# A change to a kernel

A Trainium2 kernel in raw Bass. Each change is traced through the code before it is run; then its result is given, and at the end why.

## The inputs

From the reference program:

~~~python
kernel_name = 'mk_flamingo_gated_d1_seqx_r2_091c78'
~~~

The reference program's inputs, by name, type and shape:

~~~text
x: float32 [16, 256, 512]
ctx_1024: float32 [16, 256, 512]
g_xattn: float32 [1]
g_ffn: float32 [1]
L0_xattn_Wq: float32 [512, 512]
L0_xattn_Wk: float32 [512, 512]
L0_xattn_Wv: float32 [512, 512]
L0_xattn_Wo: float32 [512, 512]
L0_xattn_bo: float32 [512]
L0_ffn_router_w: float32 [512, 8]
L0_ffn_w_gate: float32 [8, 512, 256]
L0_ffn_w_up: float32 [8, 512, 256]
L0_ffn_w_down: float32 [8, 256, 512]
L0_ffn_ws_gate: float32 [512, 512]
L0_ffn_ws_up: float32 [512, 512]
L0_ffn_ws_down: float32 [512, 512]
~~~

## The kernel

This version passes the check below. Parts that the changes do not touch are left out, as marked.

~~~python
from contextlib import ExitStack
from typing import Callable, NamedTuple
import concourse.bass as bass
from concourse import mybir
F32 = mybir.dt.float32
F32R = mybir.dt.float32r
F16 = mybir.dt.float16
BF16 = mybir.dt.bfloat16
I32 = mybir.dt.int32
ALU = mybir.AluOpType
ACT = mybir.ActivationFunctionType
AX = mybir.AxisListType
P = 128
B, S, D = 16, 256, 512
H = 16
DH = D // H
C = D // P
# ... lines 18 to 21 left out
E, F, TOP = 8, 256, 6
NE = E + 2
NEG = -3.0e38
BLK = 512
BT = BLK // P
FC = F // P
RSQRT_MAGIC = float(0x5F3759DF)
DMA = 16
# ... lines 30 to 41 left out
def wait(eng, sem, value):
    if not isinstance(value, int) or value > 0:
        eng.wait_ge(sem, value)
# ... lines 45 to 77 left out
def gated_block(nc, x, ctx_t, g_xattn, g_ffn, wq_t, wk_t, wv_t, wo_t, bo, router, w_gate, w_up, w_down, out):
    with ExitStack() as ctx:
# ... lines 80 to 89 left out
        with nc.Block() as block:
            @block.sync
            def _(sp):
# ... lines 93 to 95 left out
            def _(pool):
# ... lines 97 to 99 left out
            def _(act):
# ... lines 101 to 103 left out
            def _(dve):
# ... lines 105 to 107 left out
            def _(pe):
                first.tensor(pe)
                second.tensor(pe)
def attention(nc, ctx, memory, x, ctx_t, g_xattn, g_ffn, wq_t, wk_t, wv_t, wo_t, bo, x1, x1_stored, ident, gates, tanh_gates):
    def sb(name, shape, dt=F32):
        return memory.enter_context(nc.sbuf_tensor(name, shape, dt))
    def psum(name, shape):
        return memory.enter_context(nc.psum_tensor(name, shape, F32))
    def sem(name):
        return ctx.enter_context(nc.semaphore(name))
# ... lines 118 to 142 left out
    Y_LATE = 2
# ... lines 144 to 160 left out
    stacked = [[sem(f"stacked{i}_{j}") for j in range(JH)] for i in range(2)]
# ... lines 162 to 188 left out
    def lagging(i, s, lag):
        back = s < lag
# ... lines 191 to 210 left out
    def build(start):
# ... lines 212 to 261 left out
        def gpsimd(pool):
# ... lines 263 to 275 left out
            def context_lo(n):
                pool.wait_ge(c_hi_made, n.times(1, 1))
                pool.tensor_tensor(c_lo[:], c_in[:], c_hi[:].bitcast(F32), ALU.subtract).then_inc(c_lo_made, 1)
            def run(i):
                n, o, ln = i + 1, i + -1, i + 2
                for s in range(H):
                    if s in V_SPLIT and has(i, 1):
                        t, parts = V_SPLIT.index(s), v_parts[n.parity()]
                        pool.wait_ge(v2_made, n.times(T, t + 1))
                        pool.tensor_tensor(parts[:, t, 2, :], v_rest[:], parts[:, t, 1, :], ALU.subtract).then_inc(v3_made, 1)
                    if s == C_SLOT and has(i, 2):
                        context_lo(ln)
                    if s == RES_SLOT and has(i, -1):
                        pool.wait_ge(res_loaded, o.times(DMA, DMA))
                        for t in range(T):
                            pool.tensor_tensor(x_res[:, t, :], x_res[:, t, :], bias[:], ALU.add).then_inc(res_made, 1)
# ... lines 292 to 378 left out
        def vector(dve):
            NORM_STEPS = 2 * T + 2
            PER_GROUP = 2
            def statistics(ln):
# ... lines 383 to 391 left out
                dve.tensor_scalar(var_eps[:], mv[:, :, 1], EPS, None, ALU.add).then_inc(norm_chain, 1)
# ... lines 393 to 397 left out
                dve.tensor_scalar(rstd[:].bitcast(I32), shifted[:], -1.0, RSQRT_MAGIC, ALU.mult,
                                  ALU.add).then_inc(guess_made, 1)
            def normalise(ln):
                dve.wait_ge(rstd_made, ln.times(1, 1))
                for t in range(T):
                    dve.tensor_scalar(x_in[:, t, :], x_in[:, t, :], mv[:, t, 0:1], rstd[:, t:t + 1],
                                      ALU.subtract, ALU.mult).then_inc(xn_made, 1)
            statistics(At(0, 2, 0))
            def weights_lo(n):
                dve.wait_ge(w_hi_made, n + 1)
                part = (slice(None), RAW_ORDER[n // 2], slice(None), slice((n % 2) * HD, (n % 2 + 1) * HD))
                dve.tensor_tensor(w_lo[part], raw[n], w_hi[part].bitcast(F32), ALU.subtract).then_inc(w_lo_made, 1)
# ... lines 410 to 413 left out
            def rows_lo(t, b, made):
                part = slice(t * P, (t + 1) * P)
                dve.tensor_tensor(t_lo[:, :, part], bank[b][:].rearrange("p (c t) -> p c t", c=C),
                                  t_hi[:, :, part].bitcast(F32), ALU.subtract).then_inc(made, 1)
            def close_group(b, g):
# ... lines 419 to 424 left out
                dve.tensor_reduce(y_sum[:], y_ps[g % 2][:].rearrange("p t h x d -> p (t h) d x"), AX.X,
                                  ALU.add).then_inc(group_chain, 1)
                dve.wait_ge(group_chain, b.times(steps, first + PER_GROUP))
                part, at = (b.parity(), g * P) if g < 2 else (Y_LATE, (g - 2) * P)
# ... lines 429 to 432 left out
            def residual(o, t):
                dve.wait_ge(o_done, o.times(T, t + 1))
                dve.wait_ge(res_made, o.times(T, t + 1))
                dve.scalar_tensor_tensor(out=x_res[:, t, :], in0=bank[t][:], scalar=tanh_gates[:, 0:1],
                                         in1=x_res[:, t, :], op0=ALU.mult, op1=ALU.add).then_inc(x1_made, 1)
            def run(i):
                n, o, ln = i + 1, i + -1, i + 2
                for s in range(H):
# ... lines 441 to 451 left out
                    if has(i, 1):
                        if s in V_EVAC:
# ... lines 454 to 456 left out
                            dve.tensor_tensor(v_rest[:], bank[t][:], v_parts[n.parity()][:, t, 0, :],
                                              ALU.subtract).then_inc(v_rest_made, 1)
# ... lines 459 to 462 left out
                        for slots, hi, lo, hi_made, made in ((Q_EVAC, q_hi, q_lo, q_hi_made, q_lo_made),
                                                             (K_EVAC, k_hi, k_lo, k_hi_made, k_lo_made)):
                            if s in slots:
# ... lines 466 to 468 left out
                                dve.tensor_tensor(lo[:, part, :], bank[u][:].rearrange("p (m t) -> p m t", m=PAIR),
                                                  hi[:, part, :].bitcast(F32), ALU.subtract).then_inc(made, 1)
# ... lines 471 to 477 left out
                    if (bh := lagging(i, s, TR_LAG)):
                        b, h = bh
                        dve.wait_ge(pt_hi_made, b.times(H, h + 1))
                        dve.tensor_tensor(pt_lo[h % 2][:], pt_ps[h % 2][:, 0:3 * P], pt_hi[h % 2][:],
                                          ALU.subtract).then_inc(pt_lo_made, 1)
# ... lines 483 to 495 left out
        def tensor(pe):
# ... lines 497 to 513 left out
            def rows(hi, lo, part=slice(0, S)):
# ... lines 515 to 517 left out
            def split(mat, first, halves=2):
                wait(pe, w_lo_made, 2 * RAW_ORDER.index(mat) + halves if first else 0)
# ... lines 520 to 524 left out
            def units(i, s):
# ... lines 526 to 568 left out
                if has(i, -1):
# ... lines 570 to 580 left out
                    for t in range(T):
                        if s in O_SLOTS[t]:
# ... lines 583 to 586 left out
                            elif half == 0 and has(i, 1):
                                pe.wait_ge(v_rest_made, n.times(T, T))
                            ins = three_pass(bank[t][:], rows(t_hi, t_lo, tile(t)), weight(WO), HALF_CHUNKS[half])
                            if half == 1:
                                ins.then_inc(o_done, 1)
            def run(i):
                for s in range(H):
# ... lines 594 to 603 left out
                    if (bh := lagging(i, s, PV_LAG)):
# ... lines 605 to 612 left out
                        for t, blocks in ((0, ((0, 0),)), (1, ((1, 0), (2, 1)))):
                            for k, (blk, key) in enumerate(blocks):
                                last = k == len(blocks) - 1
                                dst = y_ps[g % 2][:, t, hg]
                                pe.matmul(dst, pt_hi[h % 2][:, tile(blk)], v[:, key, 0:2, col], start=(k == 0), stop=False)
                                pe.matmul(dst[:, 1], pt_hi[h % 2][:, tile(blk)], v[:, key, 2, col], start=False, stop=False)
                                ins = pe.matmul(dst, pt_lo[h % 2][:, tile(blk)], v[:, key, 0:2, col], start=False, stop=last)
# ... lines 620 to 631 left out
def experts(nc, ctx, x1, x1_stored, router, w_gate, w_up, w_down, out, ident, tanh_gates):
    def sb(name, shape, dt=F32):
        return ctx.enter_context(nc.sbuf_tensor(name, shape, dt))
    def sem(name):
        return ctx.enter_context(nc.semaphore(name))
    QUARTERS, GROUPS = 4, 2
    BLOCKS = QUARTERS * GROUPS
    TILES = GROUPS * BT
    STAGES = QUARTERS * NE
    GATE, UP, DOWN = range(3)
    CH, FH = C // 2, F // 2
    A11, A12, S1, S2, S3, S4, A22 = range(7)
    B11, B21, T1, B22, T2, T3, T4 = range(7)
    PARTS = 7
    ALPHA, BETA, GAMMA, DELTA = range(4)
    PRODUCTS = ((A11, B11, ALPHA), (S2, T2, BETA), (A12, B21, ALPHA), (S1, T1, GAMMA),
                (S3, T3, DELTA), (S4, B22, GAMMA), (A22, T4, DELTA))
    P1, P6, P2, P5, P7, P3, P4 = range(1, 8)
    LAST_USE = {B11: P1, T2: P6, B21: P2, T1: P5, T3: P7, B22: P3, T4: P4}
    C11, C21, C12, C22 = range(4)
    U2, V, SUM22, SUM12, SUM21 = range(1, 6)
    SUMS = 5
    HIDDEN = (C11, C21, C22, C12)
    GATED = (C22, C12, C21)
    ops_hi = sb("ops_hi", [P, 2, PARTS, CH, FH], F32R)
    x_rows = sb("x_rows", [P, BT, D])
    r_w, r_parts = sb("router_w", [P, C, E]), sb("r_parts", [P, C, 2, E], F32R)
    before = sb("before", [P, E, E])
# ... lines 660 to 663 left out
    top, total, inverse = sb("top", [P, TILES]), sb("total", [P, TILES]), sb("inverse", [P, TILES])
    shift, weights, share = sb("shift", [P, TILES, E]), sb("weights", [P, TILES, E]), sb("share", [P, TILES, E])
    sb("space0", [P, 24])
    acc = [sb("acc0", [P, BT, D])]
    ops_lo = sb("ops_lo", [P, 2, PARTS, CH, FH], F32R)
    g_raw, u_raw = sb("g_raw", [P, C, F]), sb("u_raw", [P, C, F])
    rank, logit = sb("rank", [P, TILES, E]), sb("logit", [P, TILES, E])
    scale = sb("scale", [P, QUARTERS, TILES, NE])
    sb("space1", [P, 64])
    acc.append(sb("acc1", [P, BT, D]))
    hidden = sb("hidden", [P, 4, BLK])
    d_raw = sb("d_raw", [P, FC, D])
    w_sums = sb("w_sums", [P, 4, CH, FH])
    d_hi, d_lo = ([sb(f"d_{n}{i}", [P, FC, D], F32R) for i in range(2)] for n in ("hi", "lo"))
# ... lines 678 to 690 stand in the diff
    raw_loaded = [sem(f"e_raw_loaded{i}") for i in range(3)]
    r_loaded = sem("r_loaded")
    x1_loaded = [sem(f"x1_loaded{i}") for i in range(BLOCKS)]
    acc_loaded = [sem(f"acc_loaded{i}") for i in range(TILES)]
    stored = [sem(f"stored{i}") for i in range(TILES)]
    e_rstd_made, e_offset_made, e_pool_passed = sem("e_rstd_made"), sem("e_offset_made"), sem("e_pool_passed")
    before_set, before_made, e_pool_chain = sem("before_set"), sem("before_made"), sem("e_pool_chain")
    w_sum_made, x_sum_made, gated_made = sem("w_sum_made"), sem("x_sum_made"), sem("gated_made")
# ... lines 699 to 705 stand in the diff
    shift_made, scale_made, shared_set = sem("shift_made"), sem("scale_made"), sem("shared_set")
    product_done, ring_done = sem("product_done"), sem("ring_done")
    x1_v = x1.rearrange("(k t p) d -> k p t d", p=P, t=BT)
    out_v = out.rearrange("(k t p) d -> k p t d", p=P, t=BT)
    g_v = w_gate.rearrange("e (c p) f -> e p c f", p=P)
# ... lines 711 to 718 stand in the diff
        return m % NE == NE - 1
    def following(m):
# ... lines 721 to 740 stand in the diff
        return dn_ps[USE[use] % RING]
    def after(*use):
# ... lines 743 to 754 stand in the diff
        raw = raws[which]
        if part == W_A:
            return raw[:, :, 0:FH].rearrange("p (a c) f -> p a c f", a=2)
        if part == W_B:
            return raw[:, CH:, FH:].unsqueeze(1)
# ... lines 760 to 764 left out
    def load_acc(sp, q, t):
        sp.dma_start(acc[t // BT][:, t % BT, :], x1_v[GROUPS * q + t // BT][:, t % BT, :]).then_inc(acc_loaded[t], DMA)
    def weights_hi(act, j, parts):
        m, which = j // 2, j % 2
        for part in parts:
            if part == W_A:
                act.wait_ge(raw_loaded[which], DMA * (m + 1))
                wait(act, product_done, PARTS * (j - 1))
                act.copy(ops_hi[:, which, W_PARTS[W_A]], w_source(which, W_A)).then_inc(ops_hi_made, 1)
            elif part == W_C1:
# ... lines 775 to 778 left out
    def weights_lo(dve, j, part):
        which, part_of = j % 2, W_PARTS[part]
        dve.wait_ge(ops_hi_made, 3 * j + (1, 2, 2, 3)[part])
        dve.tensor_tensor(ops_lo[:, which, part_of], w_source(which, part), ops_hi[:, which, part_of].bitcast(F32),
                          ALU.subtract).then_inc(ops_lo_made, 1)
    def weights_sums(pool, j):
        which = j % 2
        raw = raws[which]
        a11, a12, a21, a22 = raw[:, :CH, :FH], raw[:, CH:, :FH], raw[:, :CH, FH:], raw[:, CH:, FH:]
        pool.wait_ge(raw_loaded[which], DMA * (j // 2 + 1))
        wait(pool, ops_lo_made, 4 * (j - 1) + W_C2 + 1)
        pool.tensor_tensor(w_sums[:, 0], a21, a22, ALU.add).then_inc(w_sum_made, 1)
        pool.tensor_tensor(w_sums[:, 2], a11, a21, ALU.subtract).then_inc(w_sum_made, 1)
        pool.wait_ge(w_sum_made, 4 * j + 1)
        pool.tensor_tensor(w_sums[:, 1], w_sums[:, 0], a11, ALU.subtract).then_inc(w_sum_made, 1)
        pool.wait_ge(w_sum_made, 4 * j + 3)
        pool.tensor_tensor(w_sums[:, 3], a12, w_sums[:, 1], ALU.subtract).then_inc(w_sum_made, 1)
    def down_hi(act, m):
        act.wait_ge(raw_loaded[DOWN], DMA * (m + 1))
        if m >= 2:
            act.wait_ge(ring_done, after("down", m - 2, TILES - 1))
        act.copy(d_hi[m % 2][:], d_raw[:]).then_inc(d_hi_made, 1)
    def down_lo(dve, m):
        dve.wait_ge(d_hi_made, m + 1)
        dve.tensor_tensor(d_lo[m % 2][:], d_raw[:], d_hi[m % 2][:].bitcast(F32), ALU.subtract).then_inc(d_lo_made, 1)
    NORM_STEPS, NEWTON = 2 * BT + 2, 12
    def statistics(dve, k):
        at, s = NORM_STEPS * k, k % 2
# ... lines 807 to 809 left out
        dve.wait_ge(e_norm_chain, at + BT)
# ... lines 811 to 813 left out
        dve.wait_ge(e_norm_chain, at + 2 * BT)
        dve.tensor_scalar(var_eps[:, s], mv[:, s, :, 1], EPS, None, ALU.add).then_inc(e_norm_chain, 1)
        dve.wait_ge(e_norm_chain, at + 2 * BT + 1)
# ... lines 817 to 819 left out
        dve.wait_ge(e_norm_chain, at + 2 * BT + 2)
        dve.tensor_scalar(rstd[:, s].bitcast(I32), shifted[:, s], -1.0, RSQRT_MAGIC, ALU.mult,
                          ALU.add).then_inc(e_guess_made, 1)
# ... lines 823 to 836 left out
    def start_sync(sp):
        sp.wait_ge(x1_stored, GROUPS * BLK // S * DMA)
        for k in range(GROUPS):
# ... lines 840 to 843 left out
    def start_scalar(act):
        for k in range(GROUPS):
# ... lines 846 to 850 left out
    def start_vector(dve):
        for k in range(GROUPS):
# ... lines 853 to 857 left out
        dve.tensor_tensor(r_parts[:, :, 1, :], r_w[:], r_parts[:, :, 0, :].bitcast(F32), ALU.subtract).then_inc(r_lo_made, 1)
    def start_gpsimd(pool):
        pool.memset(before[:], 1.0).then_inc(before_set, 1)
        pool.wait_ge(before_set, 1)
        pool.affine_select(out=before[:], in_=before[:], compare_op=ALU.is_gt, fill=0.0, base=0,
                           pattern=[[1, E], [-1, E]], channel_multiplier=0).then_inc(before_made, 1)
        for k in range(GROUPS):
            inverse_std(pool, k)
# ... lines 866 to 871 stand in the diff
        load_raw(sp, GATE, 1)
        for m in range(STAGES):
            q, e, n = m // NE, m % NE, following(m)
            if n is not None and e == LOAD_AT[1]:
                sp.wait_ge(ring_done, after("rows", n, BT - 1))
                load_rows(sp, GROUPS * n + 1)
            if m + 1 < STAGES:
                sp.wait_ge(ops_lo_made, 4 * (2 * m + 2))
                load_raw(sp, UP, (m + 1) % NE)
                sp.wait_ge(d_lo_made, m + 1)
                load_raw(sp, DOWN, (m + 1) % NE)
            if n is not None and e == LOAD_AT[0]:
                if q == 0:
                    sp.wait_ge(x1_stored, B * DMA)
                sp.wait_ge(ring_done, after("rows", q, TILES - 1))
                load_rows(sp, GROUPS * n)
# ... lines 888 to 951 stand in the diff
        def copy_first(j):
            act.wait_ge(product_done, PARTS * j + P1)
            act.copy(first[:], gu_ps[ALPHA][:]).then_inc(first_made, 1)
        def silu_first(m):
            act.wait_ge(product_done, PARTS * 2 * m + P2)
            act.activation(gated[:, C11, :], gu_ps[ALPHA][:], ACT.Silu).then_inc(silu_made, 1)
        def silu(m, blk):
            act.wait_ge(sum_made, SUMS * 2 * m + (SUM22, SUM12, SUM21)[GATED.index(blk)])
            act.activation(gated[:, blk, :], gated[:, blk, :], ACT.Silu).then_inc(silu_made, 1)
        def hidden_hi(m, blk):
            if blk == C11:
                act.wait_ge(h11_made, m + 1)
            else:
                act.wait_ge(gated_made, 3 * m + GATED.index(blk) + 1)
            if m and blk in (C11, C21):
                act.wait_ge(ring_done, after("down", m - 1, BT - 1))
            elif m:
                act.wait_ge(ring_done, after("down", m - 1, TILES - 1))
            act.copy(h_hi[:, blk, :], hidden[:, blk, :]).then_inc(h_hi_made, 1)
# ... lines 971 to 984 stand in the diff
            silu_first(m)
            silu(m, C22)
            silu(m, C12)
# ... lines 988 to 1036 stand in the diff
        def link(q, step, ins):
            ins.then_inc(route_chain, 1)
            dve.wait_ge(route_chain, ROUTE_STEPS * q + step)
        wide = [P, TILES, E]
        def largest(q):
            dve.wait_ge(ring_done, after("back", q, 0))
            both = ring("back", q, 0)[:, 0:TILES * 2 * E].rearrange("p (t x e) -> p t e x", t=TILES, x=2)
            dve.tensor_reduce(logit[:], both, AX.X, ALU.add).then_inc(ring_read, 1)
            dve.wait_ge(ring_read, after("back", q, 0))
            link(q, 1, dve.tensor_reduce(top[:], logit[:], AX.X, ALU.max))
            dve.tensor_tensor(shift[:], logit[:], top[:].unsqueeze(2).to_broadcast(wide), ALU.subtract).then_inc(shift_made, 1)
        def shares(q):
            dve.wait_ge(exp_made, q + 1)
            link(q, 2, dve.tensor_reduce(total[:], weights[:], AX.X, ALU.add))
            link(q, 3, dve.reciprocal(inverse[:], total[:]))
            link(q, 4, dve.tensor_tensor(share[:], weights[:], inverse[:].unsqueeze(2).to_broadcast(wide), ALU.mult))
        def route(q):
            mine, others = share[:].unsqueeze(3).to_broadcast(pairs_shape), share[:].unsqueeze(2).to_broadcast(pairs_shape)
            link(q, 5, dve.tensor_tensor(ahead, others, mine, ALU.is_gt))
            link(q, 6, dve.tensor_tensor(equal, others, mine, ALU.is_equal))
            link(q, 7, dve.tensor_tensor(equal, equal, before[:].unsqueeze(1).to_broadcast(pairs_shape), ALU.mult))
            link(q, 8, dve.tensor_tensor(ahead, ahead, equal, ALU.add))
            link(q, 9, dve.tensor_reduce(rank[:], ahead, AX.X, ALU.add))
            link(q, 10, dve.scalar_tensor_tensor(out=rank[:], in0=rank[:], scalar=TOP - 0.5, in1=share[:],
                                                 op0=ALU.is_lt, op1=ALU.mult))
            link(q, 11, dve.tensor_scalar(scale[:, q, :, 0:E], rank[:], tanh_gates[:, 1:2], None, ALU.mult))
        def target(j, blk):
            return (hidden if j % 2 == UP else gated)[:, blk, :]
        def second_sum(j):
            dve.wait_ge(product_done, PARTS * j + P6)
            dve.wait_ge(first_made, j + 1)
            dve.tensor_tensor(second[:], gu_ps[BETA][:], first[:], ALU.add).then_inc(sum_made, 1)
        def third_sum(j):
            dve.wait_ge(product_done, PARTS * j + P5)
            dve.wait_ge(sum_made, SUMS * j + U2)
            dve.tensor_tensor(target(j, C22), gu_ps[GAMMA][:], second[:], ALU.add).then_inc(sum_made, 1)
        def sum_22(j):
            dve.wait_ge(product_done, PARTS * j + P7)
            dve.wait_ge(sum_made, SUMS * j + V)
            dve.tensor_tensor(target(j, C22), gu_ps[DELTA][:], target(j, C22), ALU.add).then_inc(sum_made, 1)
        def sum_12(j):
            dve.wait_ge(product_done, PARTS * j + P3)
            dve.tensor_tensor(target(j, C12), gu_ps[GAMMA][:], second[:], ALU.add).then_inc(sum_made, 1)
        def sum_21(j):
            dve.wait_ge(product_done, PARTS * j + P4)
            dve.tensor_tensor(target(j, C21), gu_ps[DELTA][:], second[:], ALU.add).then_inc(sum_made, 1)
        def hidden_first(m):
            dve.wait_ge(product_done, PARTS * (2 * m + 1) + P2)
            dve.wait_ge(silu_made, 4 * m + 1)
            dve.tensor_tensor(hidden[:, C11, :], gu_ps[ALPHA][:], gated[:, C11, :], ALU.mult).then_inc(h11_made, 1)
        def hidden_lo(m, blk):
            dve.wait_ge(h_hi_made, 4 * m + HIDDEN.index(blk) + 1)
            dve.tensor_tensor(h_lo[:, blk, :], hidden[:, blk, :], h_hi[:, blk, :].bitcast(F32),
                              ALU.subtract).then_inc(h_lo_made, 1)
        def add(m, t):
            q, e = m // NE, m % NE
            part = acc[t // BT][:, t % BT, :]
            if e == 0:
                dve.wait_ge(acc_loaded[t], DMA * (q + 1))
            else:
                dve.wait_ge(ring_read, after("down", m - 1, t))
            dve.wait_ge(ring_done, after("down", m, t))
            dve.scalar_tensor_tensor(out=part, in0=ring("down", m, t)[:], scalar=scale[:, q, t, e:e + 1], in1=part,
                                     op0=ALU.mult, op1=ALU.add).then_inc(ring_read, 1)
        for q in range(QUARTERS):
            ins = dve.tensor_copy(scale[:, q, :, E:], tanh_gates[:, 1:2].unsqueeze(2).to_broadcast([P, TILES, NE - E]))
# ... lines 1103 to 1115 stand in the diff
            q, e, n = m // NE, m % NE, following(m)
            prepares, more = n is not None and closes(m), m + 1 < STAGES
            gate, up = 2 * m, 2 * m + 1
            for g in range(GROUPS):
                if n is not None and e == ROWS_AT[g]:
                    for t in range(BT):
# ... lines 1122 to 1128 stand in the diff
                weights_lo(dve, up, W_A)
            third_sum(gate)
            if late:
                weights_lo(dve, up, W_C1)
            sum_22(gate)
            if late:
                weights_lo(dve, up, W_C2)
            down_lo(dve, m)
            sum_12(gate)
            sum_21(gate)
# ... lines 1139 to 1207 stand in the diff
        def rows(q, t):
            dst = ring("rows", q, t)
            pe.wait_ge(e_xn_made, TILES * q + t + 1)
            wait(pe, ring_read, free("rows", q, t))
            for c in range(C):
                ins = pe.transpose(dst[:, c * P:(c + 1) * P],
                                   rows_in(GROUPS * q + t // BT)[:, t % BT, c * P:(c + 1) * P], ident[:])
            ins.then_inc(ring_done, 1)
        def logits(q, g):
            dst = ring("logits", q, g)[0:2 * E, :]
# ... lines 1218 to 1224 stand in the diff
                    for i, part in enumerate((xo_lo, xo_hi)):
                        ins = pe.matmul(dst, r_parts[:, chunk + c].rearrange("p x e -> p (x e)"), part[:, b, c, :],
                                        start=(b == B11 and c == 0 and i == 0),
                                        stop=(b == terms[-1][0] and c == CH - 1 and i == 1))
            ins.then_inc(ring_done, 1)
        def back(q):
            dst = ring("back", q, 0)
            pe.wait_ge(ring_read, after("logits", q, GROUPS - 1))
            for t in range(TILES):
                ins = pe.transpose(dst[:, t * 2 * E:(t + 1) * 2 * E], logits_t[:, t * P:(t + 1) * P], ident[0:2 * E, 0:2 * E])
            ins.then_inc(ring_done, 1)
        def product(j, k):
            a, b, bank = PRODUCTS[k]
            which = j % 2
            begins = bank not in [p[2] for p in PRODUCTS[:k]]
            for c in range(CH):
                for i, (x, y) in enumerate(PASSES):
                    ins = pe.matmul(gu_ps[bank][:], ops[x][:, which, a, c, :], xo[y][:, b, c, :],
                                    start=(begins and c == 0 and i == 0), stop=(c == CH - 1 and i == len(PASSES) - 1), skip_group_check=True)
            ins.then_inc(product_done, 1)
# ... lines 1245 to 1278 stand in the diff
                pe.wait_ge(d_lo_made, m + 1)
            pe.wait_ge(h_lo_made, 4 * m + 2 * (g + 1))
            for t in range(BT):
                use = "down", m, BT * g + t
                wait(pe, ring_read, free(*use))
                for f in range(FC):
                    for i, (x, y) in enumerate(PASSES):
                        ins = pe.matmul(ring(*use)[:], h[x][:, FC * g + f, t * P:(t + 1) * P], (d_hi, d_lo)[y][m % 2][:, f, :],
                                        start=(f == 0 and i == 0), stop=(f == FC - 1 and i == len(PASSES) - 1))
# ... lines 1288 to 1295 stand in the diff
                if n is not None and e == ROWS_AT[g]:
                    for t in range(BT):
# ... lines 1298 to 1315 stand in the diff
    import concourse.bacc as bacc
    from concourse.bass_utils import run_bass_kernel_spmd
    a = {k: np.asarray(v) for k, v in inputs.items()}
    lay = np.ascontiguousarray
# ... lines 1320 to 1322 left out
    arrays = {
# ... lines 1324 to 1330 left out
        "wo_t": lay(a["L0_xattn_Wo"].T),
        "bo": a["L0_xattn_bo"],
        "router": a["L0_ffn_router_w"],
        "w_gate": with_shared(a["L0_ffn_w_gate"], a["L0_ffn_ws_gate"], 1),
# ... lines 1335 to 1341 stand in the diff
    result = run_bass_kernel_spmd(nc, [{f"in_{k}": v for k, v in arrays.items()}], core_ids=[0])
    return result.results[0]["out_0"].reshape(B, S, D)
~~~

## The check

Each version is built for the chip and then run in the instruction-level simulator with its race detector on. The run must end, and the outputs must be finite and agree with the reference within bounds. A version can fail by a data race, a semaphore race, a deadlock, NaN or inf, wrong values, a read of memory that it has not written, or a refusal by the build. The simulator fills memory that was never written with NaN and refuses most reads of bytes that still belong to an earlier tile.

## Change 1, to the kernel above

~~~diff
--- before.py
+++ after.py
@@ -678,13 +678,13 @@
     logits_t = sb("logits_t", [2 * E, GROUPS * BLK])
     xo_hi, xo_lo = sb("xo_hi", [P, PARTS, CH, BLK], F32R), sb("xo_lo", [P, PARTS, CH, BLK], F32R)
     x_t = sb("x_t", [P, GROUPS, C, BLK])
-    t_sum = sb("t_sum", [P, CH, BLK])
+    t_sum = [sb(f"t_sum{i}", [P, CH, BLK]) for i in range(3)]
     gated = sb("gated", [P, 4, BLK])
     h_hi, h_lo = sb("h_hi", [P, 4, BLK], F32R), sb("h_lo", [P, 4, BLK], F32R)
     first, second = sb("first", [P, BLK]), sb("second", [P, BLK])
     pairs_shape = [P, TILES, E, E]
-    ahead = t_sum[:, 0, :].rearrange("p (t a b) -> p t a b", t=TILES, a=E)
-    equal = t_sum[:, 1, :].rearrange("p (t a b) -> p t a b", t=TILES, a=E)
+    ahead = t_sum[0][:, 0, :].rearrange("p (t a b) -> p t a b", t=TILES, a=E)
+    equal = t_sum[0][:, 1, :].rearrange("p (t a b) -> p t a b", t=TILES, a=E)
     gu_ps = [ctx.enter_context(nc.psum_tensor(f"gate_up{i}", [P, BLK], F32)) for i in range(4)]
     RING = 4
     dn_ps = [ctx.enter_context(nc.psum_tensor(f"down{i}", [P, D], F32)) for i in range(RING)]
@@ -699,7 +699,8 @@
     e_xn_made, ops_hi_made, d_hi_made, r_hi_made = sem("e_xn_made"), sem("ops_hi_made"), sem("d_hi_made"), sem("r_hi_made")
     xo_hi_made, first_made, silu_made, h_hi_made = sem("xo_hi_made"), sem("first_made"), sem("silu_made"), sem("h_hi_made")
     exp_made = sem("exp_made")
-    ops_lo_made, d_lo_made, r_lo_made, xo_lo_made = sem("ops_lo_made"), sem("d_lo_made"), sem("r_lo_made"), sem("xo_lo_made")
+    ops_lo_made, d_lo_made, r_lo_made = sem("ops_lo_made"), sem("d_lo_made"), sem("r_lo_made")
+    xo_lo_made, xo_lo_pooled = sem("xo_lo_made"), sem("xo_lo_pooled")
     sum_made, h11_made, h_lo_made = sem("sum_made"), sem("h11_made"), sem("h_lo_made")
     ring_read = sem("ring_read")
     e_guess_made, e_norm_chain, route_chain = sem("e_guess_made"), sem("e_norm_chain"), sem("route_chain")
@@ -711,8 +712,8 @@
     u_v = w_up.rearrange("e (c p) f -> e p c f", p=P)
     d_v = w_down.rearrange("e (f p) d -> e p f d", p=P)
     raws = (g_raw, u_raw, d_raw)
-    ROWS_AT = (7, 9)
-    LOAD_AT, STATS_AT, NORM_AT = (4, 7), (5, 7), (6, 8)
+    ROWS_AT = (6, 8)
+    LOAD_AT, STATS_AT, NORM_AT = (3, 6), (4, 6), (5, 7)
     def opens(m):
         return m % NE == 0
     def closes(m):
@@ -721,20 +722,21 @@
         q = m // NE + 1
         return q if q < QUARTERS else None
     def ring_uses():
-        order = [("rows", 0, t) for t in range(TILES)] + [("logits", 0, g) for g in range(GROUPS)]
+        order = [("rows", 0, t) for t in range(TILES)]
         for m in range(STAGES):
             q, n = m // NE, following(m)
             for g in range(GROUPS):
                 if n is not None and m % NE == ROWS_AT[g]:
                     order += [("rows", n, BT * g + t) for t in range(BT)]
             if opens(m):
+                order += [("logits", q, g) for g in range(GROUPS)]
+            if m:
+                order += [("down", m - 1, t) for t in range(BT)]
+            if opens(m):
                 order.append(("back", q, 0))
-            else:
-                order += [("down", m - 1, t) for t in range(TILES)]
-            if closes(m):
-                order += [("down", m, t) for t in range(TILES)]
-                if n is not None:
-                    order += [("logits", n, g) for g in range(GROUPS)]
+            if m:
+                order += [("down", m - 1, t) for t in range(BT, TILES)]
+        order += [("down", STAGES - 1, t) for t in range(TILES)]
         return {use: k for k, use in enumerate(order)}
     USE = ring_uses()
     def ring(*use):
@@ -743,12 +745,22 @@
         return USE[use] + 1
     def free(*use):
         return USE[use] + 1 - RING
+    def x_lo_by(eng, q, b):
+        eng.wait_ge(xo_hi_made, PARTS * q + XO.index(b) + 1)
+        eng.tensor_tensor(xo_lo[:, b], X_SOURCE[b], xo_hi[:, b].bitcast(F32),
+                          ALU.subtract).then_inc(xo_lo_pooled if b in ON_POOL else xo_lo_made, 1)
+    def wait_x_lo(eng, q, b):
+        mine = [x for x in XO if (x in ON_POOL) == (b in ON_POOL)]
+        eng.wait_ge(xo_lo_pooled if b in ON_POOL else xo_lo_made, len(mine) * q + mine.index(b) + 1)
     def rows_in(k):
         return hidden if k == 1 else x_rows
     def x_half(b):
         return x_t[:, b // 2, CH * (b % 2):CH * (b % 2 + 1), :]
     X11, X21, X12, X22 = range(4)
-    X_SOURCE = {B11: x_half(X11), B21: x_half(X21), T1: t_sum[:], B22: x_half(X22), T2: x_half(X11), T3: x_half(X12), T4: x_half(X21)}
+    X_SOURCE = {B11: x_half(X11), B21: x_half(X21), T1: t_sum[0][:], B22: x_half(X22), T2: t_sum[1][:], T3: x_half(X12), T4: t_sum[2][:]}
+    XO = (B11, T2, B21, T1, T3, B22, T4)
+    ON_POOL = (T1, B22, T4)
+    X_SUMS = (T1, T2, T3, T4)
     W_PARTS = (slice(A11, A12 + 1), slice(S1, S2 + 1), slice(S3, S4 + 1), slice(A22, A22 + 1))
     W_A, W_C1, W_C2, W_B = range(4)
     def w_source(which, part):
@@ -866,6 +878,11 @@
         for j in range(2):
             weights_sums(pool, j)
     def sync(sp):
+        LATE = 4
+        def store(q, t):
+            sp.wait_ge(ring_read, after("down", NE * q + NE - 1, t))
+            sp.dma_start(out_v[GROUPS * q + t // BT][:, t % BT, :],
+                         acc[t // BT][:, t % BT, :]).then_inc(stored[t], DMA)
         for t in range(TILES):
             load_acc(sp, 0, t)
         sp.wait_ge(ops_lo_made, 4)
@@ -888,64 +905,61 @@
             if m + 2 < STAGES:
                 sp.wait_ge(ops_lo_made, 4 * (2 * m + 3))
                 load_raw(sp, GATE, (m + 2) % NE)
-            if closes(m):
-                LATE = 4
+            if opens(m) and q:
                 for t in range(TILES + LATE):
                     if t < TILES:
-                        sp.wait_ge(ring_read, after("down", m, t))
-                        sp.dma_start(out_v[GROUPS * q + t // BT][:, t % BT, :],
-                                     acc[t // BT][:, t % BT, :]).then_inc(stored[t], DMA)
-                    if t >= LATE and n is not None:
-                        sp.wait_ge(stored[t - LATE], DMA * (q + 1))
-                        load_acc(sp, n, t - LATE)
+                        store(q - 1, t)
+                    if t >= LATE:
+                        sp.wait_ge(stored[t - LATE], DMA * q)
+                        load_acc(sp, q, t - LATE)
+        for t in range(TILES):
+            store(QUARTERS - 1, t)
         for t in range(TILES):
             sp.wait_ge(stored[t], DMA * QUARTERS)
+    ROUTE_STEPS = 11
     def gpsimd(pool):
-        def x_first(q):
+        def x_sums(q):
+            at = len(X_SUMS) * q
             pool.wait_ge(ring_read, after("rows", q, TILES - 1))
-            pool.tensor_tensor(t_sum[:], x_half(X12), x_half(X11), ALU.subtract).then_inc(x_sum_made, 1)
-        def x_second(q):
-            pool.wait_ge(xo_lo_made, PARTS * q + B11 + 1)
-            pool.wait_ge(x_sum_made, 3 * q + 1)
-            pool.tensor_tensor(x_half(X11), x_half(X22), t_sum[:], ALU.subtract).then_inc(x_sum_made, 1)
-        def x_rest(q):
+            for b in XO:
+                wait_x_lo(pool, q - 1, b) if q else None
+            if q:
+                pool.wait_ge(route_chain, ROUTE_STEPS * q)
+            pool.tensor_tensor(t_sum[0][:], x_half(X12), x_half(X11), ALU.subtract).then_inc(x_sum_made, 1)
+            pool.wait_ge(x_sum_made, at + 1)
+            pool.tensor_tensor(t_sum[1][:], x_half(X22), t_sum[0][:], ALU.subtract).then_inc(x_sum_made, 1)
             pool.tensor_tensor(x_half(X12), x_half(X22), x_half(X12), ALU.subtract).then_inc(x_sum_made, 1)
-            pool.wait_ge(xo_lo_made, PARTS * q + B21 + 1)
-            pool.wait_ge(x_sum_made, 4 * q + 2)
-            pool.tensor_tensor(x_half(X21), x_half(X21), x_half(X11), ALU.subtract).then_inc(x_sum_made, 1)
+            pool.wait_ge(x_sum_made, at + 2)
+            pool.tensor_tensor(t_sum[2][:], x_half(X21), t_sum[1][:], ALU.subtract).then_inc(x_sum_made, 1)
         def gate_hidden(m, blk):
             pool.wait_ge(sum_made, SUMS * (2 * m + 1) + (SUM22, SUM12, SUM21)[GATED.index(blk)])
             pool.wait_ge(silu_made, 4 * m + 2 + GATED.index(blk))
             pool.tensor_tensor(hidden[:, blk, :], hidden[:, blk, :], gated[:, blk, :], ALU.mult).then_inc(gated_made, 1)
-        x_first(0)
-        x_second(0)
-        x_rest(0)
+        x_sums(0)
+        for b in ON_POOL:
+            x_lo_by(pool, 0, b)
         for m in range(STAGES):
             q, e, n = m // NE, m % NE, following(m)
             prepares = n is not None and closes(m)
             if m + 1 < STAGES:
                 weights_sums(pool, 2 * m + 2)
             if prepares:
-                x_first(n)
+                x_sums(n)
             if m + 1 < STAGES:
                 weights_sums(pool, 2 * m + 3)
-            if prepares:
-                x_second(n)
-            for blk in GATED:
+            for k, blk in enumerate(GATED):
                 gate_hidden(m, blk)
-            if prepares:
-                x_rest(n)
+                if prepares:
+                    x_lo_by(pool, n, ON_POOL[k])
             for g in range(GROUPS):
                 if n is not None and e == STATS_AT[g]:
                     inverse_std(pool, GROUPS * n + g)
     def scalar(act):
         def x_hi(q, b):
-            if b in (B11, B21):
-                act.wait_ge(ring_read, after("rows", q, BT - 1))
-            elif b == B22:
-                act.wait_ge(ring_read, after("rows", q, TILES - 1))
+            if b in X_SUMS:
+                act.wait_ge(x_sum_made, len(X_SUMS) * q + X_SUMS.index(b) + 1)
             else:
-                act.wait_ge(x_sum_made, 4 * q + (T1, T2, T3, T4).index(b) + 1)
+                act.wait_ge(ring_read, after("rows", q, (TILES if b == B22 else BT) - 1))
             if q:
                 act.wait_ge(product_done, PARTS * (2 * NE * q - 1) + LAST_USE[b])
             act.copy(xo_hi[:, b], X_SOURCE[b]).then_inc(xo_hi_made, 1)
@@ -971,14 +985,13 @@
         def exponentials(q):
             act.wait_ge(shift_made, q + 1)
             act.activation(weights[:], shift[:], ACT.Exp).then_inc(exp_made, 1)
-        for b in (B11, B21, T1, B22, T2, T3, T4):
+        for b in XO:
             x_hi(0, b)
         for m in range(STAGES):
             q, e, n = m // NE, m % NE, following(m)
             prepares, more = n is not None and closes(m), m + 1 < STAGES
-            if m == 0 or not opens(m - 1):
-                copy_first(2 * m)
-            if not opens(m):
+            copy_first(2 * m)
+            if m:
                 hidden_hi(m - 1, C22)
                 hidden_hi(m - 1, C12)
             down_hi(act, m)
@@ -988,49 +1001,41 @@
             if more:
                 weights_hi(act, 2 * m + 2, (W_A,))
             silu(m, C21)
-            if opens(m):
-                copy_first(2 * m + 1)
             if more:
                 weights_hi(act, 2 * m + 2, (W_C1, W_B))
-            if opens(m):
-                exponentials(q)
-            else:
-                copy_first(2 * m + 1)
+            copy_first(2 * m + 1)
             if prepares:
                 x_hi(n, B11)
             hidden_hi(m, C11)
             if prepares:
+                x_hi(n, T2)
                 x_hi(n, B21)
-                x_hi(n, T1)
-                x_hi(n, B22)
+            if opens(m):
+                exponentials(q)
             for g in range(GROUPS):
                 if n is not None and e == NORM_AT[g]:
                     normalise(act, GROUPS * n + g)
             if more:
                 weights_hi(act, 2 * m + 3, (W_A,))
-            if opens(m):
-                copy_first(2 * m + 2)
+            if prepares:
+                x_hi(n, T1)
+                x_hi(n, T3)
             hidden_hi(m, C21)
+            if prepares:
+                x_hi(n, B22)
+                x_hi(n, T4)
             if more:
                 weights_hi(act, 2 * m + 3, (W_C1, W_B))
-            if prepares:
-                x_hi(n, T2)
-            if closes(m):
-                hidden_hi(m, C22)
-                hidden_hi(m, C12)
-            if prepares:
-                x_hi(n, T3)
-                x_hi(n, T4)
+        hidden_hi(STAGES - 1, C22)
+        hidden_hi(STAGES - 1, C12)
     def vector(dve):
-        ROUTE_STEPS = 11
         def rows(q, t):
             dve.wait_ge(ring_done, after("rows", q, t))
             part = slice(t % BT * P, (t % BT + 1) * P)
             dve.tensor_copy(x_t[:, t // BT, :, part],
                             ring("rows", q, t)[:].rearrange("p (c t) -> p c t", c=C)).then_inc(ring_read, 1)
         def x_lo(q, b):
-            dve.wait_ge(xo_hi_made, PARTS * q + b + 1)
-            dve.tensor_tensor(xo_lo[:, b], X_SOURCE[b], xo_hi[:, b].bitcast(F32), ALU.subtract).then_inc(xo_lo_made, 1)
+            x_lo_by(dve, q, b)
         def copy_logits(q, g):
             dve.wait_ge(ring_done, after("logits", q, g))
             dve.tensor_copy(logits_t[:, g * BLK:(g + 1) * BLK], ring("logits", q, g)[0:2 * E, :]).then_inc(ring_read, 1)
@@ -1103,13 +1108,9 @@
         ins.then_inc(shared_set, 1)
         for t in range(TILES):
             rows(0, t)
-        for b in (B11, B21, T1, B22):
-            x_lo(0, b)
-        for b in (T2, T3, T4):
+        for b in (B11, T2, B21, T3):
             x_lo(0, b)
         dve.wait_ge(x1_stored, B * DMA)
-        for g in range(GROUPS):
-            copy_logits(0, g)
         dve.wait_ge(shared_set, 1)
         dve.wait_ge(before_made, 1)
         for m in range(STAGES):
@@ -1122,7 +1123,7 @@
                         rows(n, BT * g + t)
             late = m and (opens(m) or opens(m - 1))
             second_sum(gate)
-            if not opens(m):
+            if m:
                 hidden_lo(m - 1, C22)
                 hidden_lo(m - 1, C12)
             if late:
@@ -1139,69 +1140,58 @@
             if late:
                 weights_lo(dve, up, W_B)
             if opens(m):
-                largest(q)
+                for g in range(GROUPS):
+                    copy_logits(q, g)
             for t, part in enumerate((W_A, W_C1, W_C2, W_B)):
-                if not opens(m):
+                if m:
                     add(m - 1, t)
                 if more:
                     weights_lo(dve, gate + 2, part)
+            if opens(m):
+                largest(q)
             second_sum(up)
+            hidden_first(m)
+            if prepares:
+                x_lo(n, B11)
+            third_sum(up)
+            hidden_lo(m, C11)
             if opens(m):
                 shares(q)
-            if prepares:
-                x_lo(n, B11)
-            hidden_first(m)
-            third_sum(up)
-            hidden_lo(m, C11)
             sum_22(up)
             if prepares:
-                x_lo(n, B21)
-            if opens(m):
-                route(q)
+                x_lo(n, T2)
             for g in range(GROUPS):
                 if n is not None and e == STATS_AT[g]:
                     statistics(dve, GROUPS * n + g)
             sum_12(up)
             sum_21(up)
-            if opens(m):
-                hidden_lo(m, C21)
-            elif not closes(m):
+            early = more and not (closes(m) or opens(m))
+            if m:
                 add(m - 1, BT)
-                hidden_lo(m, C21)
+            hidden_lo(m, C21)
+            if prepares:
+                x_lo(n, B21)
+            if m:
                 add(m - 1, BT + 1)
+            if early:
                 weights_lo(dve, up + 2, W_A)
+            if prepares:
+                x_lo(n, T3)
+            if m:
                 add(m - 1, BT + 2)
+            if early:
                 weights_lo(dve, up + 2, W_C1)
+            if m:
                 add(m - 1, BT + 3)
+            if early:
                 weights_lo(dve, up + 2, W_C2)
                 weights_lo(dve, up + 2, W_B)
-            else:
-                add(m - 1, BT)
-                if prepares:
-                    x_lo(n, T1)
-                hidden_lo(m, C21)
-                add(m - 1, BT + 1)
-                if prepares:
-                    x_lo(n, B22)
-                add(m - 1, BT + 2)
-                add(m - 1, BT + 3)
-                if prepares:
-                    x_lo(n, T2)
-                hidden_lo(m, C22)
-                hidden_lo(m, C12)
-                add(m, 0)
-                add(m, 1)
-                if prepares:
-                    x_lo(n, T3)
-                add(m, 2)
-                add(m, 3)
-                if prepares:
-                    x_lo(n, T4)
-                for t in range(BT, TILES):
-                    add(m, t)
-                if prepares:
-                    for g in range(GROUPS):
-                        copy_logits(n, g)
+            if opens(m):
+                route(q)
+        hidden_lo(STAGES - 1, C22)
+        hidden_lo(STAGES - 1, C12)
+        for t in range(TILES):
+            add(STAGES - 1, t)
     def tensor(pe):
         PASSES = ((0, 0), (1, 0), (0, 1))
         ops, xo, h = (ops_hi, ops_lo), (xo_hi, xo_lo), (h_hi, h_lo)
@@ -1218,7 +1208,8 @@
             terms = ((B11, 0), (B21, CH)) if g == 0 else ((B11, 0), (T1, 0), (B22, CH))
             if q == 0:
                 pe.wait_ge(r_lo_made, 1)
-            pe.wait_ge(xo_lo_made, PARTS * q + max(b for b, _ in terms) + 1)
+            for b, _ in terms:
+                wait_x_lo(pe, q, b)
             wait(pe, ring_read, free("logits", q, g))
             for b, chunk in terms:
                 for c in range(CH):
@@ -1245,34 +1236,36 @@
         def products(m, which):
             j = 2 * m + which
             q, opening = m // NE, opens(m) and which == GATE
+            def operand(b):
+                if opening:
+                    wait_x_lo(pe, q, b)
             pe.wait_ge(ops_lo_made, 4 * j + W_A + 1)
             if which == UP:
                 pe.wait_ge(silu_made, 4 * m + 1)
             else:
                 wait(pe, h11_made, m)
-            if opening:
-                pe.wait_ge(xo_lo_made, PARTS * q + B21 + 1)
+            operand(B11)
             product(j, P1 - 1)
             pe.wait_ge(ops_lo_made, 4 * j + W_C1 + 1)
             wait(pe, sum_made, SUMS * (j - 1) + U2)
-            if opening:
-                pe.wait_ge(xo_lo_made, PARTS * q + T2 + 1)
+            operand(T2)
             product(j, P6 - 1)
             pe.wait_ge(first_made, j + 1)
+            operand(B21)
             product(j, P2 - 1)
             wait(pe, sum_made, SUMS * (j - 1) + SUM12)
+            operand(T1)
             product(j, P5 - 1)
             pe.wait_ge(ops_lo_made, 4 * j + W_C2 + 1)
             wait(pe, sum_made, SUMS * (j - 1) + SUM21)
-            if opening:
-                pe.wait_ge(xo_lo_made, PARTS * q + T3 + 1)
+            operand(T3)
             product(j, P7 - 1)
             pe.wait_ge(sum_made, SUMS * j + V)
+            operand(B22)
             product(j, P3 - 1)
             pe.wait_ge(ops_lo_made, 4 * j + W_B + 1)
             pe.wait_ge(sum_made, SUMS * j + SUM22)
-            if opening:
-                pe.wait_ge(xo_lo_made, PARTS * q + T4 + 1)
+            operand(T4)
             product(j, P4 - 1)
         def down(m, g):
             if g == 0:
@@ -1288,8 +1281,6 @@
                 ins.then_inc(ring_done, 1)
         for t in range(TILES):
             rows(0, t)
-        for g in range(GROUPS):
-            logits(0, g)
         for m in range(STAGES):
             q, e, n = m // NE, m % NE, following(m)
             for g in range(GROUPS):
@@ -1298,18 +1289,17 @@
                         rows(n, BT * g + t)
             products(m, GATE)
             if opens(m):
+                for g in range(GROUPS):
+                    logits(q, g)
+            if m:
+                down(m - 1, 0)
+            if opens(m):
                 back(q)
-            else:
-                down(m - 1, 0)
             products(m, UP)
-            if not opens(m):
+            if m:
                 down(m - 1, 1)
-            if closes(m):
-                down(m, 0)
-                down(m, 1)
-                if n is not None:
-                    for g in range(GROUPS):
-                        logits(n, g)
+        down(STAGES - 1, 0)
+        down(STAGES - 1, 1)
     return Start(start_sync, start_gpsimd, start_scalar, start_vector), Engines(sync, gpsimd, scalar, vector, tensor)
 def kernel(**inputs):
     import numpy as np
@@ -1335,7 +1325,7 @@
         "w_up": with_shared(a["L0_ffn_w_up"], a["L0_ffn_ws_up"], 1),
         "w_down": with_shared(a["L0_ffn_w_down"], a["L0_ffn_ws_down"], 0),
     }
-    nc = bacc.Bacc("TRN2", target_bir_lowering=False, num_devices=1)
+    nc = bacc.Bacc("TRN2", target_bir_lowering=False, num_devices=1, dynamic_dma_scratch_size=1024)
     aps = {k: nc.dram_tensor(f"in_{k}", v.shape, mybir.dt.from_np(v.dtype), kind="ExternalInput").ap() for k, v in arrays.items()}
     out = nc.dram_tensor("out_0", (B * S, D), F32, kind="ExternalOutput").ap()
     gated_block(nc, **aps, out=out)
~~~

### Trace

1. The hunks, in order.
- `t_sum` becomes three [P, 2, 512] buffers; `ahead` and `equal` view `t_sum[0]`.
- New semaphore `xo_lo_pooled`.
- `ROWS_AT` (6, 8), `LOAD_AT` (3, 6), `STATS_AT` (4, 6), `NORM_AT` (5, 7).
- `ring_uses` reorders the PSUM ring: logits at an opening stage, then downs 0-3 of the stage before, then back, then downs 4-7.
- `x_lo_by`, `wait_x_lo`, `XO`, `ON_POOL`, and new sources for T2 and T4.
- Sync: stores and acc loads move to the next opening stage.
- Pool: `x_sums`, plus three of the seven xo_lo subtractions.
- Scalar: new order of copies and hidden_hi.
- Vector: new order of adds, copy_logits, largest, shares and route.
- PE: `wait_x_lo`, logits after the gate products, back between the two down halves.
- `dynamic_dma_scratch_size=1024`.

2. Space. Old listed buffers: ops_hi 14336, x_rows 8192, router and before 640, the small [P, TILES..] group 960, acc0 8192, ops_lo 14336, raws 8192, rank/logit 512, scale 1280, space1 256, acc1 8192, hidden 8192, d_raw 4096, w_sums 4096, d_hi/d_lo 16384, logits_t 4096, xo 57344, x_t 16384, t_sum 4096, gated 8192, h 16384, first/second 4096: 208448 bytes, plus left-out ones. The Trainium skill's SBUF page gives 224 KiB less 16 KiB of scratch, or 212992. The new sum is 216640 plus the same remainder. If the argument shrinks the scratch to 1 KiB, the room is 228352. The old build bounds the remainder at about 4.5 KiB, so it fits. Whether a shifted buffer meets a live attention buffer depends on left-out allocations.

3. xo_lo counting. Scalar copies in `XO` order: B11, T2, B21, T1, T3, B22, T4, both at the start and in stage 9. Vector subtracts B11, T2, B21, T3; Pool subtracts T1, B22, T4. `wait_x_lo` filters `XO` to the same two lists, with 4q and 3q as bases. Each semaphore has one producing engine. For q = 1, T3 gives 4 + 4 = 8 and T4 gives 3 + 3 = 6. The counts hold.

4. Can `x_sums` overwrite something still read? It waits for all seven xo_lo parts of q-1 and for `route_chain` 11q, covering the views in `t_sum[0]`. The in-place X12 sum is issued after `x_sum_made` reached at+1, so the first sum has read X12. T4's sum waits at+2, the second Pool sum; in Pool's program order the third increment follows it. Can route's `ahead` overwrite `t_sum[0]` before Pool has read it for T1? Vector has passed `copy_logits(q, 1)`, whose matmuls waited for T1's xo_lo. Closed.

5. Does the new order hang? Stage 0: PE runs gate products, logits(0, g), back, up products. Vector runs copy_logits and largest, then hidden_first and hidden_lo C11; Scalar does hidden_hi C11 and then exponentials, which `shares` awaits. Stage 9: Scalar's x_hi(T3) waits P7 of j = 19, which needs earlier sums and `sum_made` SUM21 of j = 18; x_hi(B22) waits P3, which needs V from `third_sum`, issued by Vector before its hidden_lo C11. T4 waits P4, needing SUM22, also issued before x_lo(T2). Pool's B22 and T4 subtractions follow gate_hidden calls that need only stage 9 sums and silus. No cycle appears.

6. Acc turnover. At m = 10 SP stores tile t after `after("down", 9, t)`, and loads the next after `stored`. Its preceding wait, `ops_lo_made` 4 * 23 = 92, is met by weights_lo of j = 22 inside the first add loop of stage 10. `add(10, t)`, in stage 11, waits `acc_loaded[t]` at 32. Closed.

7. Ring order against engines. Stage 0: rows 0-7, logits 8 and 9, back 10. back's bank is 10 % 4 = 2, last used by rows 6. back waits `ring_read` at 10, beyond free = 7. Fine.

8. Stage 10. Let logits(1, 0) have index k. Then logits(1, 1) is k+1, downs (9, 0..3) are k+2 to k+5, back(1) is k+6, downs (9, 4..7) are k+7 to k+10. PE issues exactly that order, and Vector reads in it: copy_logits twice, add(9, 0) to add(9, 3), largest.

9. Which read frees back's bank? (k+6) % 4 equals (k+2) % 4, the bank of down(9, 0). `free("back", 1, 0)` would be k+3. The printed body waits only `pe.wait_ge(ring_read, after("logits", q, GROUPS - 1))`, which is k+2: both logits copied, add(9, 0) not yet done. Does an earlier PE wait supply k+3? down(9, 0) waits k-1, down(9, 1) waits k, down(9, 2) waits k+1, down(9, 3) waits k+2. None reaches it.

10. Could another semaphore order it? Between down(9, 0) and back(1) the PE has only `h_lo_made` 4*9+2 and `d_lo_made` 10, waited at the head of the down group. Vector does both before add(9, 0), so neither proves that add complete. Neither does anything in `largest`, which follows back. In the old order back sat right after the logits, at k+2 with free k-1, so the logits wait was enough; four downs now lie between.

11. The consequence: add(9, 0) reads `ring("down", 9, 0)` with `scalar_tensor_tensor` while transposes of back(1) may write the same bank, on all 128 partitions. The Trainium skill's PSUM page says that engines must be guarded by bank × quadrant and that the chip does not arbitrate. Even if timing lets Vector finish during downs 1-3, no semaphore orders the pair. The same holds at stages 20 and 30.

12. The remaining ring uses: down(9, 4) at k+7 waits free k+4; rows and logits wait their own `free`. Only back relies on a fixed neighbour.

13. Weighing: the certain fault is the missing order of back(1) after add(9, 0), met in stage 10 on every schedule. Space and placement are minor unseen risks; no deadlock or count fault was found. The forecast is a data race on a PSUM ring bank.

Verdict before the run: it fails with a data race (chance of passing: 4 in 100).

### Result

The version deadlocked.

~~~text
DeadlockException: Deadlock detected!
simulate(): machine quiescent with 8 timeline(s) still parked — deadlock:
  Core 0: ACT waits for PL, PL waits for ACT.
  Core 0: ACT is stuck at I-5537 (EventSemaphore, just before kernel.py:984): gated_made (Sem202) is 29 and must be >= 30. PL I-2032 (TensorTensor, kernel.py:937) would add 1, but comes 2 instructions after I-2029, where PL is stuck; 90 more instructions would add to it.
  Core 0: PL is stuck at I-2029 (TensorTensor, kernel.py:750): xo_hi_made (Sem207) is 12 and must be >= 13. ACT I-5541 (TensorCopy, kernel.py:965) would add 1, but comes 3 instructions after I-5537, where ACT is stuck; 15 more instructions would add to it.
  Core 0: PE is stuck at I-22507 (EventSemaphore, just before kernel.py:1233): first_made (Sem208) is 20 and must be >= 21. ACT I-5549 (TensorCopy, kernel.py:968) would add 1, but comes 8 instructions after I-5537, where ACT is stuck; 59 more instructions would add to it.
  Core 0: DVE is stuck at I-10584 (TensorTensor, kernel.py:1094): h_hi_made (Sem210) is 37 and must be >= 38. ACT I-5538 (TensorCopy, kernel.py:984) would add 1, but comes 1 instruction after I-5537, where ACT is stuck; 122 more instructions would add to it.
  Core 0: SP is stuck at I-719 (DMACopy, kernel.py:774): ops_lo_made (Sem212) is 84 and must be >= 88. DVE I-10606 (TensorTensor, kernel.py:794) would add 1, but comes 13 instructions after I-10584, where DVE is stuck; 235 more instructions would add to it.
~~~

## Trying a fix

The message shows ACT and PL waiting for each other in stage 9. ACT, in `hidden_hi(9, C21)`, needs `gated_made` at 3*9 + 3 = 30; it is 29. The increment is PL's `gate_hidden(9, C21)`, which follows `x_lo_by(pool, 1, B22)`. That needs `xo_hi_made` at 7 + 5 + 1 = 13; it is 12. ACT's `x_hi(1, B22)` would supply it but stands after `hidden_hi(m, C21)`. The change's new interleaving set this off; PE, DVE and SP are stuck downstream. A repair must put that copy before the hidden copy; doing it on ACT keeps the `XO` order and Pool's interleaving. Separately, steps 9 to 11 hold: `back` waits k+2 where reuse of its bank needs k+3, so it gets its own `free` wait, with the logits wait kept for `logits_t`.

~~~diff
--- before.py
+++ after.py
@@ -1021,7 +1021,7 @@
                 x_hi(n, T1)
                 x_hi(n, T3)
+                x_hi(n, B22)
             hidden_hi(m, C21)
             if prepares:
-                x_hi(n, B22)
                 x_hi(n, T4)
             if more:
@@ -1222,4 +1222,5 @@
             dst = ring("back", q, 0)
             pe.wait_ge(ring_read, after("logits", q, GROUPS - 1))
+            wait(pe, ring_read, free("back", q, 0))
             for t in range(TILES):
                 ins = pe.transpose(dst[:, t * 2 * E:(t + 1) * 2 * E], logits_t[:, t * P:(t + 1) * P], ident[0:2 * E, 0:2 * E])
~~~

`x_hi(n, B22)` needs only P3 of j = 19 and rows already read; the preceding `weights_hi` of j = 21 waits for all products through j = 19. Pool then reaches its C21 product and ACT goes on. The count 13 is unchanged. The added wait asks for `add(9, 0)`, which Vector issues before `largest`, so it closes no cycle. No buffer grows. The main risk is a race in a later stage that the deadlock hid. Chance of passing: 85 in 100.

The patched version passed the check.

The run confirms that the two hunks together pass the check; the patched version was not run on a chip. The moved copy cures the deadlock and adds no semaphore wait. It gives up only the C21 hidden copy's place ahead of B22's on ACT. The try says that a repair "must" put that copy before the hidden copy, which is too strong: by the printed order, issuing `gate_hidden` for C21 ahead of the B22 subtraction on Pool would break the cycle too. The added wait in `back` supplies a needed order, but no run tested that hunk alone, so it is not proven.

## Why change 1 failed

The rule, from the code and the message, is that an engine's stream passes a `wait_ge` only once its count is reached, so nothing queued behind the wait can supply it. Before the change, Pool never waited on `xo_hi_made`, and ACT issued `x_hi(n, B22)` ahead of `hidden_hi(m, C21)`.

For the PSUM ring, a bank may be rewritten only after the read of its last use, which `free` counts. Before the change `back` came right after the logits, so their own wait was enough.

A chip would hang too: the cycle lies in the semaphores and program order, whatever the timing. That chip run is not run.

The trace in hindsight. Step 5 failed: "Pool's B22 and T4 subtractions follow gate_hidden calls that need only stage 9 sums and silus. No cycle appears." B22 follows two of the three gate calls, not all of them. The step looked at what the gate calls need and not at what ACT still needs from the third one.

Steps 9 to 11 hold as arithmetic. The patched version closes that gap with its own `free` wait. The race is likely real, but no run showed it: in the failing version PE parked in the gate products of stage 10, ahead of back(1).

Step 13 is false in saying that the stage 10 fault is met on every schedule, since stage 9 stops the run first, and its forecast of a data race missed the deadlock.

To carry over. When work moves to another engine and is interleaved with its existing work, write both engines' unrolled orders side by side for the stage concerned. Check each wait's target against what the other engine still has queued ahead of the increment.
